# A change to a kernel

A Trainium2 kernel in raw Bass for eight cores. Each change is traced through the code before it is run; then its result is given, and at the end why.

## The inputs

From the reference program:

~~~python
kernel_name = 'mk_recurrent_d1_jaxref_2048_0c05b8'
def setup_inputs(seed: int = 0):
    np.random.seed(seed)
    _w = jnp.asarray
    def _L0_attn_setup():
        import jax, jax.numpy as jnp
        import numpy as np
        B, N, E = (4, 4096, 2048)
        H_DIM = 2048
        HEADS = 16
        DH = H_DIM // HEADS
        LN_EPS = 1e-05
        def _heads(t):
            b, n, _ = t.shape
            return t.reshape(b, n, HEADS, DH).transpose(0, 2, 1, 3)
        def _layernorm(x, g, b):
            mu = jnp.mean(x, axis=-1, keepdims=True)
            var = jnp.mean(jnp.square(x - mu), axis=-1, keepdims=True)
            return (x - mu) * jax.lax.rsqrt(var + LN_EPS) * g + b
        key = jax.random.key(seed)
        ks = jax.random.split(key, 10)
        s = 1.0 / np.sqrt(E)
        so = 1.0 / np.sqrt(H_DIM)
        return {'x': jax.random.normal(ks[0], (B, N, E), jnp.float32), 'Wqk': jax.random.normal(ks[1], (E, H_DIM), jnp.float32) * s, 'bqk': jnp.zeros((H_DIM,), jnp.float32), 'Wv': jax.random.normal(ks[2], (E, H_DIM), jnp.float32) * s, 'bv': jnp.zeros((H_DIM,), jnp.float32), 'Wu': jax.random.normal(ks[3], (E, H_DIM), jnp.float32) * s, 'bu': jnp.zeros((H_DIM,), jnp.float32), 'Wo': jax.random.normal(ks[4], (H_DIM, E), jnp.float32) * so, 'bo': jnp.zeros((E,), jnp.float32), 'ln_g': jnp.ones((H_DIM,), jnp.float32), 'ln_b': jnp.zeros((H_DIM,), jnp.float32)}
    _L0_attn_in = _L0_attn_setup()
    def _L0_ffn_setup():
        import jax, jax.numpy as jnp
        import numpy as np
        E = 8
        TOP_K = 2
        D = 2048
        F_E = 8192 // E
        EPS = 1e-06
        SCALE = E / TOP_K
        key = jax.random.key(seed)
        ks = jax.random.split(key, 6)
        B, S = (2, 2048)
        std = 0.02
        return {'hidden_states': jax.random.normal(ks[0], (B, S, D), jnp.float32), 'router_w': jax.random.normal(ks[1], (E, D), jnp.float32) * std, 'norm_w': jnp.ones((D,), jnp.float32), 'gate_w': jax.random.normal(ks[2], (E, D, F_E), jnp.float32) * std, 'up_w': jax.random.normal(ks[3], (E, D, F_E), jnp.float32) * std, 'down_w': jax.random.normal(ks[4], (E, F_E, D), jnp.float32) * std}
    _L0_ffn_in = _L0_ffn_setup()
    _d = {
        "L0_attn_x": _L0_attn_in["x"],
        "L0_attn_Wqk": _L0_attn_in["Wqk"],
        "L0_attn_bqk": _L0_attn_in["bqk"],
        "L0_attn_Wv": _L0_attn_in["Wv"],
        "L0_attn_bv": _L0_attn_in["bv"],
        "L0_attn_Wu": _L0_attn_in["Wu"],
        "L0_attn_bu": _L0_attn_in["bu"],
        "L0_attn_Wo": _L0_attn_in["Wo"],
        "L0_attn_bo": _L0_attn_in["bo"],
        "L0_attn_ln_g": _L0_attn_in["ln_g"],
        "L0_attn_ln_b": _L0_attn_in["ln_b"],
        "L0_ffn_router_w": _L0_ffn_in["router_w"],
        "L0_ffn_norm_w": _L0_ffn_in["norm_w"],
        "L0_ffn_gate_w": _L0_ffn_in["gate_w"],
        "L0_ffn_up_w": _L0_ffn_in["up_w"],
        "L0_ffn_down_w": _L0_ffn_in["down_w"],
    }
    _x0 = _d["L0_attn_x"]
    _d["L0_attn_x"] = jax.random.normal(jax.random.fold_in(jax.random.key(seed), 1), (8, 4096, 2048), dtype=_x0.dtype)
    del _x0
    return _d
~~~

## The kernel

This version passes the check below. Parts that the changes do not touch are left out, as marked.

~~~python
import numpy as np
import concourse.bass as bass
import concourse.mybir as mybir
from concourse.bass_utils import run_bass_kernel_spmd
F32 = mybir.dt.float32
BF16 = mybir.dt.bfloat16
I32 = mybir.dt.int32
AF = mybir.ActivationFunctionType
ALU = mybir.AluOpType
AX = mybir.AxisListType
NCORES = 8
D = 2048
SEQ = 4096
NT = SEQ // 128
KC = D // 128
# ... lines 16 to 18 left out
QVP = 8
NPASS = QVP + 4
NP = NT // 2
QVPAIRS = QVP * NP
PAIRS = NPASS * NP
BIG = 16
SMALL = 7
NTILE = BIG + SMALL
ORDER = sum([[2 * j, 2 * j + 1, BIG + j] for j in range(SMALL)], []) + [2 * SMALL, 2 * SMALL + 1]
NSUB = [4 if k < BIG else 2 for k in ORDER]
# ... lines 29 to 39 left out
XNT, W1, W0, XA, WK = 0, 131072, 147456, 163840, 188416
# ... lines 41 to 47 left out
YS = [(i, DN[i] + NSUB[i] * dc) for i in range(NTILE) for dc in range(4)]
WO_AT = sorted([(i, 8) for i in range(1, NTILE - 1) if NSUB[i] == 4] + [(1, 10), (4, 10)])
# ... lines 50 to 54 left out
def y_turn(group):
    count = [0] * 4
    for i, first in YS:
        s = (first // 2) % 4
        count[s] += 1
        if first <= group < first + NSUB[i]:
# ... lines 61 to 69 stand in the diff
        return nc.dram_tensor(name, shape, F32, kind="ExternalInput").ap()
    x_d = ext("x", [SEQ, D])
    wqk_d = ext("wqk", [D, D])
# ... lines 73 to 78 left out
    bo_d = ext("bo", [D])
    lng_d = ext("lng", [D])
    lnb_d = ext("lnb", [D])
    rw_d = ext("rw", [NE, D])
    nw_d = ext("nw", [D])
    gw_d = ext("gw", [NE, D, FE])
    uw_d = ext("uw", [NE, D, FE])
    dw_d = ext("dw", [NE, FE, D])
# ... lines 87 to 93 stand in the diff
    wall3 = wall.rearrange("(e p k) (c f) -> e k p c f", e=NE, p=128, k=CHUNKS, c=FC)
    def sb(name, shape, dtype):
        return nc.alloc_sbuf_tensor(name, shape, dtype).ap()
    def at(name, off, shape, dtype):
        return nc.alloc_sbuf_tensor_at(name, shape, dtype, offset=SB_END - REGION + off).ap()
    id_bf = sb("id_bf", [128, 128], BF16)
    id_f32 = sb("id_f32", [128, 128], F32)
    iot = sb("iot", [128, 128], F32)
    tri = sb("tri", [128, 128], BF16)
    ones_sq = sb("ones_sq", [128, 128], BF16)
    ones_f = sb("ones_f", [128, 32], F32)
    neg_half = sb("neg_half", [128, NT], F32)
    pos_half = sb("pos_half", [128, NT], F32)
    rwnT = sb("rwnT", [128, KC * 8], BF16)
# ... lines 108 to 111 left out
    rstd = sb("rstd", [128, 2], F32)
    lg_all = sb("lg_all", [128, NT * 8], F32)
    i_row = sb("i_row", [128, 128], F32)
    i_col = sb("i_col", [128, 1], F32)
    thr = sb("thr", [128, 16], F32)
    w8 = sb("w8", [128, 8], F32)
    i16 = sb("i16", [128, 16], F32)
    j8 = sb("j8", [128, 8], F32)
    pj8 = sb("pj8", [128, 8], F32)
    p12 = sb("p12", [128, 1], F32)
    cw = sb("cw", [128, 2 * NT], F32)
    slot_i = sb("slot_i", [128, 2 * NT], I32)
    widx = sb("widx", [128, NTILE], I32)
    tokidx = sb("tokidx", [128, TABC], I32)
# ... lines 126 to 133 stand in the diff
    nw8 = at("nw8", XNT + 4096 * 26, [8, D], F32)
    w_f32 = at("w_f32", XNT + 4096 * 8, [128, KC * 512], F32)
    x_sb = [at(f"x{i}", o, [128, D], F32)
            for i, o in enumerate((XA, XA + 8192, XNT + 4096 * 28, XNT + 4096 * 30))]
    xn_sb = [at(f"xn{i}", XA + 16384 + 4096 * i, [128, D], BF16) for i in range(2)]
    qvf = at("qvf", WK, [128, 1024], F32)
    el = at("el", WK + 4096, [128, 512], F32)
    q_bf = [at(f"q{i}", WK + 6144 + 1024 * i, [128, 512], BF16) for i in range(2)]
# ... lines 142 to 148 stand in the diff
    r_eq = rt_tile("r_eq", 1)
    r_m1 = rt_tile("r_m1", 2)
    r_m2 = rt_tile("r_m2", 3)
# ... lines 152 to 191 left out
    xgT = [at(f"xgT{i}", 49152 + 16384 * i, [128, KC * 512], BF16) for i in range(2)]
    wo_sb = at("wo", 81920, [128, KC * D], BF16)
    xg = at("xg", W0, [128, 4 * D], BF16)
    aT = [at(f"aT{i}", XA + 8192 * i, [128, FC * 512], BF16) for i in range(2)]
    sg = [at(f"sg{i}", XA + 16384 + 2048 * i, [128, 512], F32) for i in range(2)]
    yb = at("yb", WK, [128, 8 * 512], F32)
    x_t = [at(f"xt{i}", 8192 * i, [128, D], F32) for i in range(2)]
    y1 = [at("y1_0", 16384, [128, D], F32), at("y1_1", 24576, [128, D], F32), at("y1_2", WK, [128, D], F32)]
    y2 = [at("y2_0", 32768, [128, D], F32), at("y2_1", 40960, [128, D], F32)]
    m_sb = at("m", 49152, [128, D], F32)
# ... lines 202 to 211 stand in the diff
    def bank(i):
        return PS[:, 512 * i:512 * (i + 1)]
    def bank_bf(i):
        return PSB[:, 1024 * i:1024 * (i + 1)]
    kv_ps = bank(4)[:, 0:256]
    qt_ps = bank_bf(7)[:, 0:512]
    def lg_ps(t):
        o = 256 + 8 * (t % 2)
        return bank(7)[:, o:o + 8]
    sem = nc.alloc_semaphore
    def two(name):
        return [sem(f"{name}{i}") for i in range(2)]
    const_rdy, id_rdy, rwn_rdy, rwT_mm, rwT_rdy = (
        sem("const_rdy"), sem("id_rdy"), sem("rwn_rdy"), sem("rwT_mm"), sem("rwT_rdy"))
    rw_ld, wf_ld, wf_rdy = sem("rw_ld"), two("wf_ld"), sem("wf_rdy")
    x_ld = [sem(f"x_ld{i}") for i in range(4)]
    xn_st, w_ld, b_ld, conv = two("xn_st"), two("w_ld"), two("b_ld"), two("conv")
    st_rdy, mv_rdy, ve_rdy, rstd_rdy = sem("st_rdy"), sem("mv_rdy"), sem("ve_rdy"), sem("rstd_rdy")
    xn_rdy, xt_mm, xt_ev = sem("xn_rdy"), sem("xt_mm"), sem("xt_ev")
    mm_done, lg_mm, lg_ev = sem("mm_done"), sem("lg_mm"), sem("lg_ev")
# ... lines 232 to 238 stand in the diff
    xgt_mm, xgt_ev = sem("xgt_mm"), sem("xgt_ev")
# ... lines 240 to 256 stand in the diff
            slot, _, before = x_slot(t)
            if before >= 0:
                sp.wait_ge(xn_rdy, before + 1)
            sp.dma_start(out=x_sb[slot], in_=x_d[128 * t:128 * (t + 1), :]
                         ).then_inc(x_ld[slot], 16)
        def store_xn(t):
            sp.wait_ge(xn_rdy, t + 1)
            sp.dma_start(out=xn_s[128 * t:128 * (t + 1), :], in_=xn_sb[t % 2]
                         ).then_inc(xn_st[t % 2], 16)
        def load_bias(g):
            if g >= 2:
                sp.wait_ge(qv_ev, NP * (g - 1))
            b = bias[g % 2]
            if g < QVP:
                c = slice(256 * g, 256 * (g + 1))
                sp.dma_start(out=b[:, 0:256], in_=bqk_d[c].partition_broadcast(128)
                             ).then_inc(b_ld[g % 2], 16)
                sp.dma_start(out=b[:, 256:512], in_=bv_d[c].partition_broadcast(128)
                             ).then_inc(b_ld[g % 2], 16)
# ... lines 276 to 281 stand in the diff
            sp.wait_ge(qt_ev, P + 1)
            sp.dma_start(out=qt_s[2 * j:2 * j + 2, :, 256 * g:256 * (g + 1)].rearrange("t p n -> p t n"),
                         in_=qt_sb[P % 2].rearrange("p (t n) -> p t n", t=2)
                         ).then_inc(qt_st[P % 2], 16)
        def load_first_columns(h):
            w = w_f32.rearrange("p (c n) -> p c n", c=KC)[:, 8 * h:8 * (h + 1), :]
            for wd, o in ((wqk_d, 0), (wv_d, 256)):
                sp.dma_start(out=w[:, :, o:o + 256],
# ... lines 290 to 295 left out
        sp.dma_start(out=rw_sb, in_=rw_d).then_inc(rw_ld, 16)
        sp.dma_start(out=nw8, in_=nw_d.partition_broadcast(8)).then_inc(rw_ld, 16)
# ... lines 298 to 308 left out
        for P in range(QVPAIRS):
            g, j = divmod(P, NP)
# ... lines 311 to 318 left out
        for P in range(QVPAIRS, PAIRS):
            g, j = divmod(P, NP)
            if P == QVPAIRS:
# ... lines 322 to 332 stand in the diff
            sp.dma_start(out=qt_t[t % 2], in_=qt_s[t]).then_inc(qtt_ld[t % 2], 16)
# ... lines 334 to 340 stand in the diff
            sp.dma_start(out=x_t[t % 2], in_=x_d[128 * t:128 * (t + 1), :]
                         ).then_inc(xt_ld[t % 2], 16)
# ... lines 343 to 357 stand in the diff
                first_of_output()
            for dc in range(4):
                k = DN[i] + n * dc
                sp.wait_ge(y_ev, k + n)
                sp.dma_start(
                    out=y_s[SLOT0[i]:SLOT0[i] + 128 * n, 512 * dc:512 * (dc + 1)
                            ].rearrange("(j p) d -> p j d", p=128),
                    in_=yb[:, 512 * (k % 8):512 * (k % 8 + n)].rearrange("p (j d) -> p j d", j=n)
                ).then_inc(y_st[y_turn(k)[0]], 16)
        sp.wait_ge(dn_mm, DN[NTILE])
        load_qt(2)
# ... lines 369 to 385 stand in the diff
                gp.wait_ge(mm_done, NP * (g - 1))
            w = w_sb[g % 2].rearrange("p (c n) -> p c n", c=KC)
            if g < QVP:
# ... lines 389 to 392 left out
            else:
                k = g - QVP
# ... lines 395 to 397 left out
        def convert(i):
            e, k = divmod(i, CHUNKS)
# ... lines 400 to 409 left out
        def gather_x(i):
            n, c0 = NSUB[i], SLOT0[i] // 128
            if i == 0:
                gp.wait_ge(tok_rdy, 1)
                gp.wait_ge(mm_done, NP * (NPASS - 1))
                for k in range(2):
                    gp.wait_ge(xn_st[k], 16 * (NT // 2))
            else:
                gp.wait_ge(xgt_mm, XG[i])
            for j in range(n):
                gp.indirect_dma_start(
                    out=xg[:, D * j:D * (j + 1)], out_offset=None, in_=xn_s,
                    in_offset=bass.IndirectOffsetOnAxis(ap=tokidx[:, c0 + j:c0 + j + 1], axis=0)
                ).then_inc(xg_ld, 16)
        gp.memset(neg_half, -0.5)
# ... lines 425 to 431 stand in the diff
        gp.iota(w8, [[-1, 8]], base=8, channel_multiplier=0, allow_small_or_imprecise_dtypes=True)
        gp.iota(i16, [[1, 16]], channel_multiplier=0, allow_small_or_imprecise_dtypes=True)
        gp.iota(j8, [[1, 8]], channel_multiplier=0, allow_small_or_imprecise_dtypes=True)
        gp.iota(pj8, [[1, 4], [0, 2]], base=16, channel_multiplier=0,
                allow_small_or_imprecise_dtypes=True)
        gp.iota(p12, [[0, 1]], channel_multiplier=CHUNKS, allow_small_or_imprecise_dtypes=True)
        gp.iota(iot, [[1, 128]], channel_multiplier=-1, allow_small_or_imprecise_dtypes=True
                ).then_inc(const_rdy)
        def row_scale(t):
            gp.wait_ge(mv_rdy, t + 1)
            s = slice(t % 2, t % 2 + 1)
# ... lines 443 to 455 left out
        for P in range(NP, PAIRS - 8):
# ... lines 457 to 459 left out
            if P == QVPAIRS:
# ... lines 461 to 464 left out
                gp.tensor_tensor(r_rr, r_ra, r_rb, ALU.mult).then_inc(rr_step)
# ... lines 466 to 471 left out
        def gather_w(i, k):
            c = CHUNKS * i + k
            if c < RING:
                gp.wait_ge(mm_done, NP * (NPASS - 1) + c + 1)
# ... lines 476 to 487 left out
            gp.wait_ge(conv[i], 16 * (NPIECE // 2))
        for i in range(NTILE):
            for k in range(CHUNKS):
# ... lines 491 to 498 stand in the diff
                        gp.wait_ge(mm_done, PAIRS)
                    gp.dma_start(out=wo_sb[:, D * c:D * (c + 1)], in_=wo_d[128 * c:128 * (c + 1), :]
                                 ).then_inc(wo_ld, 16)
        def gather_y(t):
            if t >= 3:
                gp.wait_ge(t4_rdy, 4 * (t - 2))
            gp.indirect_dma_start(
                out=y1[t % 3], out_offset=None, in_=y_s,
                in_offset=bass.IndirectOffsetOnAxis(ap=slot_i[:, t:t + 1], axis=0)
            ).then_inc(y1_ld[t % 3], 16)
            if t >= 2:
                gp.wait_ge(yc_rdy, t - 1)
            gp.indirect_dma_start(
                out=y2[t % 2], out_offset=None, in_=y_s,
                in_offset=bass.IndirectOffsetOnAxis(ap=slot_i[:, NT + t:NT + t + 1], axis=0)
            ).then_inc(y2_ld[t % 2], 16)
        def row_scale3(t):
            gp.wait_ge(mv3_rdy, t + 1)
            s = slice(t % 2, t % 2 + 1)
            gp.tensor_scalar_add(ve3[:, s], mv3[:, 2 * (t % 2) + 1:2 * (t % 2) + 2], LN_EPS
# ... lines 519 to 543 stand in the diff
        ve.tensor_single_scalar(id_f32, iot, 0.0, ALU.is_equal)
        ve.tensor_single_scalar(tri, iot, 0.0, ALU.is_gt).then_inc(id_rdy)
        def row_stats(t):
# ... lines 547 to 555 left out
        def normalise(t):
            ve.wait_ge(rstd_rdy, t + 1)
            if t >= 2:
                ve.wait_ge(xt_mm, 2 * (t - 1))
                ve.wait_ge(xn_st[t % 2], 16 * (t // 2))
            ve.tensor_scalar(xn_sb[t % 2], x_sb[x_slot(t)[0]], mv_all[:, 2 * t:2 * t + 1],
                             rstd[:, t % 2:t % 2 + 1], ALU.subtract, ALU.mult).then_inc(xn_rdy)
        def evacuate(P):
            g, j = divmod(P, NP)
            b0 = 2 * (P % 2)
            ve.wait_ge(mm_done, P + 1)
            if j == 0:
                ve.wait_ge(b_ld[g % 2], b_target(g))
# ... lines 569 to 574 stand in the diff
                             ALU.add).then_inc(qv_ev)
        q_part = qvf.rearrange("p (i n) -> p i n", i=2)[:, :, 0:256]
        el3 = el.rearrange("p (i n) -> p i n", i=2)
        def q_transposed(P):
            g, j = divmod(P, NP)
            ve.wait_ge(kvt_mm, P + 1)
            if P >= 2:
                ve.wait_ge(qt_st[P % 2], 16 * (P // 2))
            ve.tensor_copy(qt_sb[P % 2], qt_ps).then_inc(qt_ev)
            if j == NP - 1:
                ve.tensor_copy(kv_bf[:, 256 * g:256 * (g + 1)], kv_ps).then_inc(kv_ev)
        def copy_logits(j):
            ve.wait_ge(lg_mm, j + 1)
            ve.tensor_copy(lg_all[:, 16 * j:16 * j + 16], bank(7)[:, 256:272]).then_inc(lg_ev)
# ... lines 589 to 594 left out
        def route(step):
            if step == 0:
                for i in range(2):
                    ve.wait_ge(xn_st[i], 16 * (NT // 2))
                var = mv_all.rearrange("p (t k) -> p t k", k=2)[:, :, 1]
                ve.tensor_single_scalar(r_a, var, LN_EPS, ALU.add).then_inc(rt)
                ve.tensor_scalar(r_b, var, 1.0 + RMS_EPS, LN_EPS * RMS_EPS, ALU.mult, ALU.add
                                 ).then_inc(rt)
            elif step == 1:
                ve.wait_ge(rr_step, 3)
                ve.wait_ge(lg_ev, NP)
# ... lines 606 to 612 left out
            elif step == 2:
# ... lines 614 to 618 left out
                ve.scalar_tensor_tensor(lg, r_m1, -1e30, lg, ALU.mult, ALU.add).then_inc(rt)
# ... lines 620 to 633 left out
            elif step == 4:
                ve.wait_ge(ex_done, 1)
                ve.tensor_single_scalar(r_mw, r_e, 1.0, ALU.add).then_inc(rt)
# ... lines 637 to 639 left out
                ve.tensor_single_scalar(cw[:, 0:NT], r_mw, MOE_SCALE, ALU.mult).then_inc(rt)
                ve.wait_ge(rt, 19)
                ve.tensor_mul(cw[:, NT:2 * NT], cw[:, 0:NT], r_e).then_inc(rt)
            elif step == 5:
                ve.wait_ge(rk_mm, 1)
                ve.tensor_copy(r_cs.rearrange("p (e t) -> p e t", e=8),
                               bank(6)[:, 0:256].rearrange("p (t e) -> p e t", e=8)).then_inc(rt)
# ... lines 647 to 654 left out
                ve.tensor_tensor(t_e(r_rank), t_e(bank(5)[:, 0:256]),
                                 r_cs.rearrange("p (e t) -> p t e", e=8), ALU.add).then_inc(rt)
            elif step == 6:
# ... lines 658 to 667 left out
                ve.scalar_tensor_tensor(r_sg, r_na, -2.0, r_c, ALU.mult, ALU.add).then_inc(rt)
                ve.tensor_tensor_scan(r_cA, ones_f[:, 0:8], r_na, 0.0, ALU.mult, ALU.add).then_inc(rt)
                ve.wait_ge(rt, 35)
                ve.tensor_tensor_scan(r_cS, ones_f[:, 0:8], r_sg, 0.0, ALU.mult, ALU.add).then_inc(rt)
                ve.wait_ge(rt, 37)
            elif step == 7:
                ve.tensor_sub(r_b1, r_cA, r_na).then_inc(rt)
                ve.tensor_scalar(r_ov[:, 0:1], r_cA[:, 7:8], -16.0, 0.0, ALU.add, ALU.max).then_inc(rt)
                ve.wait_ge(rt, 39)
                ve.tensor_single_scalar(r_ov[:, 0:1], r_ov[:, 0:1], 2.0, ALU.mult).then_inc(rt)
                ve.tensor_single_scalar(r_ov[:, 1:2], r_cA[:, 7:8], 2.0, ALU.mult).then_inc(rt)
                ve.tensor_single_scalar(r_b1, r_b1, 512.0, ALU.mult).then_inc(rt)
# ... lines 680 to 682 left out
                ve.tensor_single_scalar(r_a512, r_na, 512.0, ALU.mult).then_inc(rt)
                ve.wait_ge(rt, 44)
            elif step == 8:
                ve.tensor_single_scalar(r_g, r_si, float(SMALL), ALU.is_ge).then_inc(rt)
                ve.tensor_scalar(r_t, r_si, -1.0, -2.0 * BIG, ALU.mult, ALU.add).then_inc(rt)
                ve.wait_ge(rt, 46)
                ve.scalar_tensor_tensor(r_t, r_t, r_ov[:, 1:2], r_g, ALU.add, ALU.mult).then_inc(rt)
                ve.wait_ge(rt, 47)
                ve.scalar_tensor_tensor(r_t, r_t, 2.0 * BIG, r_si, ALU.add, ALU.add).then_inc(rt)
                ve.wait_ge(rt, 48)
                ve.scalar_tensor_tensor(r_db, r_t, 256.0, r_a512, ALU.mult, ALU.subtract).then_inc(rt)
# ... lines 694 to 696 left out
            elif step == 9:
# ... lines 698 to 700 left out
                ve.tensor_tensor(t_e(r_slot), t_e(r_rank), over_t(r_b1), ALU.add).then_inc(rt)
# ... lines 702 to 718 left out
            elif step == 11:
# ... lines 720 to 732 left out
                ve.tensor_scalar(r_cS, r_cS, r_ov[:, 0:1], None, ALU.add).then_inc(tile_rt)
# ... lines 734 to 749 left out
            elif step == 13:
# ... lines 751 to 753 left out
                ve.tensor_scalar(widx, r_ex[:, 0:NTILE], p12, None, ALU.add).then_inc(widx_rdy)
        def slot_rows(n):
# ... lines 756 to 759 left out
            for k in range(4):
# ... lines 761 to 764 left out
                ve.tensor_scalar(oh_hi[n % 2][:, o:o + TABC], i_row[:, 0:TABC], r_hif[:, c:c + 1],
                                 float(c % NT), ALU.is_equal, ALU.mult)
                i = ve.tensor_scalar(oh_hi[n % 2][:, o + TABC:o + 2 * TABC], i_row[:, 0:TABC],
                                     r_hif[:, c:c + 1], i_col, ALU.is_equal, ALU.mult)
            i.then_inc(oh_rdy)
        def slot_tokens():
            ve.wait_ge(tok_mm, NT // 2)
            ve.tensor_copy(r_tk, bank(4)[:, 0:2 * TABC]).then_inc(tile_rt)
# ... lines 773 to 778 stand in the diff
        normalise(1)
        row_stats(2)
# ... lines 781 to 787 left out
        for P in range(PAIRS):
            g, j = divmod(P, NP)
            if 1 <= P <= NP:
                copy_logits(P - 1)
            evacuate(P)
            if P == 0:
                ve.wait_ge(rwT_mm, 1)
                ve.tensor_copy(rwnT, bank(7)[:, 0:128]).then_inc(rwT_rdy)
            if g < QVP:
# ... lines 797 to 803 left out
                if P >= 2:
                    ve.wait_ge(kvt_mm, P - 1)
                ve.scalar_tensor_tensor(q_bf[P % 2].rearrange("p (i n) -> p i n", i=2), el3, -1.0,
                                        q_part, ALU.add, ALU.max).then_inc(q_rdy)
# ... lines 808 to 812 left out
            else:
                if P == QVPAIRS:
                    q_transposed(P - 1)
                if P < QVPAIRS + 14:
                    route(P - QVPAIRS)
                elif P < QVPAIRS + 14 + NT // 2:
# ... lines 819 to 824 stand in the diff
                ve.wait_ge(mv3_rdy, t)
            for q in range(4):
                i = ve.bn_stats(st3[:, 6 * q:6 * q + 6], bank(q))
# ... lines 828 to 869 stand in the diff
                ve.wait_ge(sg_rdy, FC * i + fc + 1)
                if fc == 0 and i >= 2:
                    ve.wait_ge(dn_mm, DN[i - 1])
                ve.tensor_mul(aT[i % 2][:, n * fc:n * (fc + 1)], sg[fc % 2][:, 0:n],
                              bank(2 + fc % 2)[:, 0:n]).then_inc(at_rdy)
            for dc in range(4):
                for j in range(NSUB[i]):
                    k = DN[i] + dc * NSUB[i] + j
                    ve.wait_ge(dn_mm, k + 1)
                    if k >= 8:
                        s, turns = y_turn(k - 8)
                        ve.wait_ge(y_st[s], 16 * turns)
                    ve.tensor_copy(yb[:, 512 * (k % 8):512 * (k % 8 + 1)], bank(4 + k % 2)).then_inc(y_ev)
                    if i == NTILE - 1:
                        group = dc * NSUB[i] + j
# ... lines 885 to 925 stand in the diff
            se.activation(xnT[:, D * t + 1024 * h:D * t + 1024 * (h + 1)], bank_bf(5 + h), AF.Identity
                          ).then_inc(xt_ev)
        def copy_xg(i, k):
            j, h = divmod(k, 2)
            n = 128 * NSUB[i]
            se.wait_ge(xgt_mm, XG[i] + k + 1)
            if i >= 2 and k == 0:
                se.wait_ge(gu_mm, FC * (i - 1))
            dst = xgT[i % 2][:, 0:KC * n].rearrange("p (c n) -> p c n", c=KC)
            se.activation(dst[:, 8 * h:8 * (h + 1), 128 * j:128 * (j + 1)],
                          bank_bf(6 + h).rearrange("p (c n) -> p c n", c=8), AF.Identity
                          ).then_inc(xgt_ev)
        v_part = qvf.rearrange("p (i n) -> p i n", i=2)[:, :, 256:512]
        def cast_columns(k):
            if k % 2 == 0:
                se.wait_ge(wf_ld[k // 2], 32)
            s = slice(2048 * k, 2048 * (k + 1))
            se.activation(w_sb[0][:, s], w_f32[:, s], AF.Identity).then_inc(wf_rdy)
# ... lines 944 to 947 left out
        for P in range(PAIRS):
# ... lines 949 to 954 left out
            if g < QVP:
                se.wait_ge(el_rdy, P + 1)
                se.activation(el, el, AF.Exp).then_inc(exp_done)
                if P >= 2:
                    se.wait_ge(kvt_mm, P - 1)
                se.activation(v_bf[P % 2].rearrange("p (i n) -> p i n", i=2), v_part, AF.Silu
                              ).then_inc(v_rdy)
            else:
                if P == QVPAIRS + 4:
# ... lines 964 to 974 stand in the diff
                    copy_xg(0, P - (PAIRS - 8))
        for i in range(NTILE):
            n = 128 * NSUB[i]
            for fc in range(FC):
                f = FC * i + fc
                se.wait_ge(gu_mm, f + 1)
                if f >= 2:
                    se.wait_ge(at_rdy, f - 1)
                se.activation(sg[fc % 2][:, 0:n], bank(fc % 2)[:, 0:n], AF.Silu).then_inc(sg_rdy)
            if i + 1 < NTILE:
                for k in range(2 * NSUB[i + 1]):
                    copy_xg(i + 1, k)
        def scale_y(t):
            se.wait_ge(y1_ld[t % 3], 16 * (t // 3 + 1))
            se.activation(y1[t % 3], y1[t % 3], AF.Identity, scale=cw[:, t:t + 1]).then_inc(y1_rdy)
        def silu_y(t):
            se.wait_ge(yc_rdy, t + 1)
            se.activation(y1[t % 3], y1[t % 3], AF.Silu).then_inc(sgy_rdy)
        def copy_zt(t):
            for h in range(2):
                se.wait_ge(zt_mm, 2 * t + h + 1)
                if t >= 2:
# ... lines 997 to 1026 stand in the diff
            for c in range(KC):
                mm = pe.transpose(bank(7)[:, 8 * c:8 * (c + 1)], rw_sb[:, 128 * c:128 * (c + 1)],
                                  id_f32[0:8, 0:8])
# ... lines 1030 to 1058 left out
        def kv_and_qt(P):
            g, j = divmod(P, NP)
            pe.wait_ge(q_rdy, P + 1)
            pe.wait_ge(v_rdy, P + 1)
# ... lines 1063 to 1077 left out
            mm.then_inc(kvt_mm)
# ... lines 1079 to 1090 left out
        for P in range(PAIRS):
# ... lines 1092 to 1110 left out
            if P == QVPAIRS + 5:
                pe.wait_ge(rt, 16)
                pe.matmul(bank(5)[:, 0:256], tri, r_mask, start=True, stop=True)
                pe.matmul(bank(6)[:, 0:256], ones_sq, r_mask, start=True, stop=True).then_inc(rk_mm)
            if QVPAIRS + 15 <= P < QVPAIRS + 15 + NT // 2:
                n = P - QVPAIRS - 15
                pe.wait_ge(oh_rdy, n + 1)
                if n == 0:
                    pe.wait_ge(kv_ev, QVP)
# ... lines 1120 to 1128 left out
        def attend(t):
            if t == 0:
                pe.wait_ge(kv_ev, QVP)
            pe.wait_ge(qtt_ld[t % 2], 16 * (t // 2 + 1))
            if t >= 1:
                pe.wait_ge(m1_rdy, t)
            for h in range(16):
                s = slice(128 * h, 128 * (h + 1))
                mm = pe.matmul(PS[:, s], qt_t[t % 2][:, s], kv_bf[:, s], start=True, stop=True)
            mm.then_inc(att_mm)
        def transpose_z(t):
            pe.wait_ge(z_rdy, t + 1)
            for h in range(2):
                if t >= 1:
                    pe.wait_ge(zt_ev, 2 * t - 1 + h)
                for k in range(8):
                    c = 8 * h + k
                    mm = pe.transpose(bank_bf(6 + h)[:, 128 * k:128 * (k + 1)],
                                      z_bf[:, 128 * c:128 * (c + 1)], id_bf)
                mm.then_inc(zt_mm)
# ... lines 1149 to 1163 stand in the diff
        for i in range(NTILE):
            n = 128 * NSUB[i]
            pe.wait_ge(xgt_ev, XG[i + 1])
            for fc in range(FC):
# ... lines 1168 to 1175 left out
                for c in range(KC):
# ... lines 1177 to 1185 left out
            group = 0
            if i + 1 < NTILE:
                transpose_xg(i + 1, 0)
                transpose_xg(i + 1, 1)
                group = 2
# ... lines 1191 to 1193 left out
            for dc in range(4):
# ... lines 1195 to 1197 left out
                for j in range(NSUB[i]):
                    k = DN[i] + dc * NSUB[i] + j
                    if k >= 2:
                        pe.wait_ge(y_ev, k - 1)
                    for c in range(FC):
                        if k == DN[i]:
                            pe.wait_ge(at_rdy, FC * i + c + 1)
                        mm = pe.matmul(bank(4 + k % 2), aT[i % 2][:, n * c + 128 * j:n * c + 128 * (j + 1)],
                                       w[:, 512 * c:512 * (c + 1)], start=(c == 0), stop=(c == FC - 1))
                    mm.then_inc(dn_mm)
                    if i == NTILE - 1 and dc * NSUB[i] + j == 13:
                        transpose_z(0)
                    if i + 1 < NTILE and group < 2 * NSUB[i + 1]:
# ... lines 1211 to 1217 stand in the diff
                attend(t + 1)
            combine(t, 0)
            combine(t, 1)
# ... lines 1221 to 1224 left out
    tile_rt, widx_rdy = sem("tile_rt"), sem("widx_rdy")
# ... lines 1226 to 1258 left out
~~~

## The check

Each version is built for the chip and then run in the instruction-level simulator with its race detector on. The run must end, and the outputs must be finite and agree with the reference within bounds. A version can fail by a data race, a semaphore race, a deadlock, NaN or inf, wrong values, a read of memory that it has not written, or a refusal by the build. The simulator fills memory that was never written with NaN and refuses most reads of bytes that still belong to an earlier tile.

## Change 1, to the kernel above

~~~diff
--- before.py
+++ after.py
@@ -61,9 +61,11 @@
             return s, count[s]
 Y_STORED = [sum((first // 2) % 4 == s for _, first in YS) for s in range(4)]
 def w_target(g):
-    return b_target(g) - 32 * (g % 2 == 0)
+    if g < QVP:
+        return 32 * (g // 2 + g % 2)
+    return 32 * (QVP // 2 - 1 + g % 2) + 16 * ((g - QVP) // 2 + 1)
 def b_target(g):
-    return 32 * (g // 2 + 1) if g < QVP else 16 * QVP + 16 * ((g - QVP) // 2 + 1)
+    return 32 * (g // 2 + 1) if g < QVP else 16 * QVP + 48 * ((g - QVP) // 2 + 1)
 def build():
     nc = bass.Bass("TRN2", target_bir_lowering=False, dynamic_dma_scratch_size=8192)
     def ext(name, shape):
@@ -87,7 +89,8 @@
     out_d = nc.dram_tensor("out", [SEQ, D], F32, kind="ExternalOutput").ap()
     xn_s = nc.dram_tensor("xn_s", [SEQ, D], BF16, kind="Internal").ap()
     qt_s = nc.dram_tensor("qt_s", [NT, 128, D], BF16, kind="Internal").ap()
-    u_s = nc.dram_tensor("u_s", [NT, 128, D], BF16, kind="Internal").ap()
+    ug_s = nc.dram_tensor("ug_s", [NT, 128, D], BF16, kind="Internal").ap()
+    ub_s = nc.dram_tensor("ub_s", [NT, 128, D], BF16, kind="Internal").ap()
     y_s = nc.dram_tensor("y_s", [SLOTS, D], F32, kind="Internal").ap()
     wall = nc.dram_tensor("wall", [NE * 128 * CHUNKS, 4096], BF16, kind="Internal").ap()
     wall4 = wall.rearrange("(e p k) (c f) -> e k p c f", e=NE, p=128, k=CHUNKS, c=16)
@@ -126,8 +129,7 @@
     mv3 = sb("mv3", [128, 4], F32)
     ve3 = sb("ve3", [128, 2], F32)
     rs3 = sb("rs3", [128, 2], F32)
-    ones_row = sb("ones_row", [1, 128], BF16)
-    bo_r = sb("bo_r", [1, D], BF16)
+    gb1 = sb("gb1", [128, 1024], F32)
     xnT = at("xnT", XNT, [128, NT * D], BF16)
     w_sb = [at("w0", W0, [128, KC * 512], BF16), at("w1", W1, [128, KC * 512], BF16)]
     rw_sb = at("rw_sb", XNT + 4096 * 24, [8, D], F32)
@@ -142,7 +144,9 @@
     v_bf = [at(f"v{i}", WK + 8192 + 1024 * i, [128, 512], BF16) for i in range(2)]
     qt_sb = [at(f"qt{i}", WK + 10240 + 1024 * i, [128, 512], BF16) for i in range(2)]
     bias = [at(f"bias{i}", WK + 12288 + 2048 * i, [128, 512], F32) for i in range(2)]
-    u_bf = [at(f"u{i}", XA + 20480 + 2048 * i, [128, 1024], BF16) for i in range(2)]
+    ug_bf = [at(f"ug{i}", XA + 20480 + 2048 * i, [128, 1024], BF16) for i in range(2)]
+    ub_bf = [at(f"ub{i}", WK + 8192 + 2048 * i, [128, 1024], BF16) for i in range(2)]
+    gb = [gb1, at("gb0", WK + 4096, [128, 1024], F32)]
     def rt_tile(name, k, n=256):
         return at(name, XA + 1024 * k, [128, n], F32)
     lg = rt_tile("lg", 0)
@@ -202,10 +206,11 @@
     zT = [at(f"zT{i}", 57344 + 4096 * i, [128, D], BF16) for i in range(2)]
     qt_t = [at(f"qtt{i}", 65536 + 4096 * i, [128, D], BF16) for i in range(2)]
     z_bf = at("z", 73728, [128, D], BF16)
-    u_t = [at("ut0", 77824, [128, D], BF16), at("ut1", XA + 20480, [128, D], BF16)]
-    g_rep = at("g_rep", W0, [128, D], F32)
-    b_rep = at("b_rep", W0 + 8192, [128, D], F32)
-    o_t = [at(f"o{i}", XA + 8192 * i, [128, D], F32) for i in range(2)]
+    ug_t = [at("ugt0", 77824, [128, D], BF16), at("ugt1", XA + 20480, [128, D], BF16)]
+    ub_t = [at(f"ubt{i}", W0 + 8192 + 4096 * i, [128, D], BF16) for i in range(2)]
+    bo_rep = at("bo_rep", W0, [128, D], F32)
+    o_t = [at("o0", XA, [128, D], F32), at("o1", XA + 8192, [128, D], F32),
+           at("o2", WK + 8192, [128, D], F32)]
     st3 = at("st3", XA + 16384, [128, 24], F32)
     PS = nc.alloc_psum_tensor("PS", [128, 4096], F32).ap()
     PSB = PS.bitcast(BF16)
@@ -232,7 +237,7 @@
     qv_ev, el_rdy, exp_done, q_rdy, v_rdy = (
         sem("qv_ev"), sem("el_rdy"), sem("exp_done"), sem("q_rdy"), sem("v_rdy"))
     kvt_mm, kv_ev, qt_ev = sem("kvt_mm"), sem("kv_ev"), sem("qt_ev")
-    qt_st, u_st = two("qt_st"), two("u_st")
+    qt_st, u_st, ug_rdy = two("qt_st"), two("u_st"), sem("ug_rdy")
     rt, rr_step, rk_mm, ex_done = sem("rt"), sem("rr_step"), sem("rk_mm"), sem("ex_done")
     oh_rdy, tok_mm, tok_rdy = sem("oh_rdy"), sem("tok_mm"), sem("tok_rdy")
     xg_ld, r_ld = sem("xg_ld"), [sem(f"r_ld{i}") for i in range(RING)]
@@ -240,17 +245,16 @@
     gu_mm, sg_rdy, at_rdy, dn_mm, y_ev = (
         sem("gu_mm"), sem("sg_rdy"), sem("at_rdy"), sem("dn_mm"), sem("y_ev"))
     y_st, wo_ld = [sem(f"y_st{i}") for i in range(4)], sem("wo_ld")
-    bo_ld, rep_ld = sem("bo_ld"), sem("rep_ld")
-    qtt_ld, ut_ld, xt_ld, out_st = two("qtt_ld"), two("ut_ld"), two("xt_ld"), two("out_st")
+    bo_ld = sem("bo_ld")
+    qtt_ld, ut_ld, xt_ld = two("qtt_ld"), two("ut_ld"), two("xt_ld")
+    out_st = [sem(f"out_st{i}") for i in range(3)]
     y1_ld, y2_ld = [sem(f"y1_ld{i}") for i in range(3)], two("y2_ld")
-    s_kept = sem("s_kept")
+    s_ev = sem("s_ev")
     att_mm, st3_rdy, mv3_rdy, ve3_rdy, rs3_rdy = (
         sem("att_mm"), sem("st3_rdy"), sem("mv3_rdy"), sem("ve3_rdy"), sem("rs3_rdy"))
-    m1_rdy, m2_rdy, z_rdy, zt_mm, zt_ev = (
-        sem("m1_rdy"), sem("m2_rdy"), sem("z_rdy"), sem("zt_mm"), sem("zt_ev"))
+    m1_rdy, z_rdy, zt_mm, zt_ev = sem("m1_rdy"), sem("z_rdy"), sem("zt_mm"), sem("zt_ev")
     y1_rdy, yc_rdy, sgy_rdy, s_mm, t4_rdy, o_rdy = (
         sem("y1_rdy"), sem("yc_rdy"), sem("sgy_rdy"), sem("s_mm"), sem("t4_rdy"), sem("o_rdy"))
-    KEPT = 2
     ROUTED = 59
     def sync_program(sp):
         def load_x(t):
@@ -276,6 +280,15 @@
             else:
                 c = slice(512 * (g - QVP), 512 * (g - QVP + 1))
                 sp.dma_start(out=b, in_=bu_d[c].partition_broadcast(128)
+                             ).then_inc(b_ld[g % 2], 16)
+                if g == QVP + 1:
+                    sp.wait_ge(kvt_mm, QVPAIRS)
+                elif g >= QVP + 2:
+                    sp.wait_ge(ug_rdy, NP * (g - 1 - QVP))
+                w = gb[g % 2]
+                sp.dma_start(out=w[:, 0:512], in_=lng_d[c].partition_broadcast(128)
+                             ).then_inc(b_ld[g % 2], 16)
+                sp.dma_start(out=w[:, 512:1024], in_=lnb_d[c].partition_broadcast(128)
                              ).then_inc(b_ld[g % 2], 16)
         def store_qt(P):
             g, j = divmod(P, NP)
@@ -322,11 +335,12 @@
                 store_qt(P - 1)
             if j == 1 and g < NPASS - 1:
                 load_bias(g + 1)
-            sp.wait_ge(v_rdy, P + 1)
+            sp.wait_ge(ug_rdy, P - QVPAIRS + 1)
             c = 512 * (g - QVP)
-            sp.dma_start(out=u_s[2 * j:2 * j + 2, :, c:c + 512].rearrange("t p n -> p t n"),
-                         in_=u_bf[P % 2].rearrange("p (t n) -> p t n", t=2)
-                         ).then_inc(u_st[P % 2], 16)
+            for u_d, u in ((ug_s, ug_bf), (ub_s, ub_bf)):
+                sp.dma_start(out=u_d[2 * j:2 * j + 2, :, c:c + 512].rearrange("t p n -> p t n"),
+                             in_=u[P % 2].rearrange("p (t n) -> p t n", t=2)
+                             ).then_inc(u_st[P % 2], 16)
         def load_qt(t):
             if t >= 2:
                 sp.wait_ge(att_mm, t - 1)
@@ -334,7 +348,8 @@
         def load_u(t):
             if t >= 2:
                 sp.wait_ge(z_rdy, t - 1)
-            sp.dma_start(out=u_t[t % 2], in_=u_s[t]).then_inc(ut_ld[t % 2], 16)
+            sp.dma_start(out=ug_t[t % 2], in_=ug_s[t]).then_inc(ut_ld[t % 2], 16)
+            sp.dma_start(out=ub_t[t % 2], in_=ub_s[t]).then_inc(ut_ld[t % 2], 16)
         def load_xt(t):
             if t >= 2:
                 sp.wait_ge(o_rdy, 4 * (t - 1))
@@ -343,15 +358,14 @@
         def first_of_output():
             for i in range(2):
                 sp.wait_ge(qt_st[i], 16 * (QVPAIRS // 2))
-                sp.wait_ge(u_st[i], 16 * (4 * NP // 2))
+                sp.wait_ge(u_st[i], 32 * (4 * NP // 2))
             sp.wait_ge(gu_mm, FC * (NTILE - 1))
             sp.wait_ge(xgt_mm, XG[NTILE])
             load_qt(0)
             load_qt(1)
             load_u(0)
             load_u(1)
-            sp.dma_start(out=g_rep, in_=lng_d.partition_broadcast(128)).then_inc(rep_ld, 16)
-            sp.dma_start(out=b_rep, in_=lnb_d.partition_broadcast(128)).then_inc(rep_ld, 16)
+            sp.dma_start(out=bo_rep, in_=bo_d.partition_broadcast(128)).then_inc(bo_ld, 16)
         for i in range(NTILE):
             n = NSUB[i]
             if i == NTILE - 1:
@@ -369,17 +383,20 @@
         load_u(2)
         load_xt(0)
         load_xt(1)
+        load_qt(3)
+        load_u(3)
         for t in range(NT):
-            if t + 3 < NT:
-                load_qt(t + 3)
-                load_u(t + 3)
-            sp.wait_ge(o_rdy, 4 * (t + 1))
-            sp.dma_start(out=out_d[128 * t:128 * (t + 1), :], in_=o_t[t % 2]
-                         ).then_inc(out_st[t % 2], 16)
+            if t + 4 < NT:
+                load_qt(t + 4)
+                load_u(t + 4)
+            for c, quarters in ((slice(0, D), 4),) if t < NT - 1 else ((slice(0, 1536), 3), (slice(1536, D), 4)):
+                sp.wait_ge(o_rdy, 4 * t + quarters)
+                sp.dma_start(out=out_d[128 * t:128 * (t + 1), c], in_=o_t[t % 3][:, c]
+                             ).then_inc(out_st[t % 3], 16)
             if t + 2 < NT:
                 load_xt(t + 2)
-        for i in range(2):
-            sp.wait_ge(out_st[i], 16 * (NT // 2))
+        for i in range(3):
+            sp.wait_ge(out_st[i], 16 * (len(range(i, NT, 3)) + (i == (NT - 1) % 3)))
     def gpsimd_program(gp):
         def load_w(g):
             if g >= 2:
@@ -425,7 +442,6 @@
         gp.memset(pos_half, 0.5)
         gp.memset(ones_f, 1.0)
         gp.memset(ones_sq, 1.0)
-        gp.memset(ones_row, 1.0)
         gp.iota(i_row, [[1, 128]], channel_multiplier=0, allow_small_or_imprecise_dtypes=True)
         gp.iota(i_col, [[0, 1]], channel_multiplier=1, allow_small_or_imprecise_dtypes=True)
         gp.iota(thr, [[256, 16]], channel_multiplier=0, allow_small_or_imprecise_dtypes=True)
@@ -491,8 +507,6 @@
                 gather_w(i, k)
                 if k == 4 and i + 1 < NTILE:
                     gather_x(i + 1)
-                if k == 8 and i == NTILE - 2:
-                    gp.dma_start(out=bo_r, in_=bo_d.rearrange("(o d) -> o d", o=1)).then_inc(bo_ld, 16)
                 if (i, k) in WO_AT:
                     c = WO_AT.index((i, k))
                     if c == 0:
@@ -519,25 +533,34 @@
                                  ).then_inc(ve3_rdy)
             gp.wait_ge(ve3_rdy, t + 1)
             gp.tensor_tensor(rs3[:, s], ve3[:, s], neg_half[:, 0:1], ALU.pow).then_inc(rs3_rdy)
-        row_scale3(0)
-        row_scale3(1)
-        for s in range(4):
-            gp.wait_ge(y_st[s], 16 * Y_STORED[s])
-        gather_y(0)
-        gather_y(1)
-        for t in range(NT):
-            if t == 0:
-                row_scale3(2)
-            elif 2 <= t < NT - 1:
-                row_scale3(t + 1)
-            if t + 2 < NT:
-                gather_y(t + 2)
+        def add_x(t):
+            gp.wait_ge(xt_ld[t % 2], 16 * (t // 2 + 1))
+            if t < NT - 1:
+                gp.wait_ge(t4_rdy, 4 * (t + 1))
+                gp.tensor_add(o_t[t % 3], o_t[t % 3], x_t[t % 2]).then_inc(o_rdy, 4)
+                return
             for dc in range(4):
                 c = slice(512 * dc, 512 * (dc + 1))
                 gp.wait_ge(t4_rdy, 4 * t + dc + 1)
-                if dc == 0:
-                    gp.wait_ge(xt_ld[t % 2], 16 * (t // 2 + 1))
-                gp.tensor_add(o_t[t % 2][:, c], o_t[t % 2][:, c], x_t[t % 2][:, c]).then_inc(o_rdy)
+                gp.tensor_add(o_t[t % 3][:, c], o_t[t % 3][:, c], x_t[t % 2][:, c]).then_inc(o_rdy)
+        row_scale3(0)
+        for t in range(NT):
+            if t + 1 < NT:
+                row_scale3(t + 1)
+            if t == 0:
+                for s in range(4):
+                    gp.wait_ge(y_st[s], 16 * Y_STORED[s])
+                gather_y(0)
+            if t + 1 < NT:
+                gather_y(t + 1)
+            if t == 2:
+                add_x(0)
+            elif t == 3:
+                add_x(1)
+                add_x(2)
+            elif t >= 4:
+                add_x(t - 1)
+        add_x(NT - 1)
     def vector_program(ve):
         ve.wait_ge(const_rdy, 1)
         ve.tensor_single_scalar(id_bf, iot, 0.0, ALU.is_equal)
@@ -569,6 +592,8 @@
             if P >= 1:
                 ve.wait_ge(v_rdy, P)
                 ve.wait_ge(q_rdy, min(P, QVPAIRS))
+            if P > QVPAIRS:
+                ve.wait_ge(ug_rdy, P - QVPAIRS)
             ve.tensor_tensor(qvf.rearrange("p (i n) -> p i n", i=2),
                              PS[:, 512 * b0:512 * (b0 + 2)].rearrange("p (i n) -> p i n", i=2),
                              bias[g % 2].unsqueeze(1).to_broadcast([128, 2, 512]),
@@ -773,6 +798,23 @@
             ve.wait_ge(tile_rt, 14)
             ve.scalar_tensor_tensor(tokidx, r_tk[:, 0:TABC], 128.0, r_tk[:, TABC:2 * TABC],
                                     ALU.mult, ALU.add).then_inc(tok_rdy)
+        def scale_u(P):
+            g, j = divmod(P, NP)
+            ve.wait_ge(v_rdy, P + 1)
+            if P == QVPAIRS:
+                ve.wait_ge(xn_st[1], 16 * (NT // 2))
+                ve.wait_ge(kvt_mm, QVPAIRS)
+            elif P == QVPAIRS + 1:
+                for i in range(2):
+                    ve.wait_ge(qt_st[i], 16 * (QVPAIRS // 2))
+            else:
+                ve.wait_ge(u_st[P % 2], 32 * ((P - QVPAIRS) // 2))
+            u = qvf.rearrange("p (i n) -> p i n", i=2)
+            for out, c in ((ug_bf, 0), (ub_bf, 512)):
+                i = ve.tensor_tensor(out[P % 2].rearrange("p (i n) -> p i n", i=2), u,
+                                     gb[g % 2][:, c:c + 512].unsqueeze(1).to_broadcast([128, 2, 512]),
+                                     ALU.mult)
+            i.then_inc(ug_rdy)
         row_stats(0)
         normalise(0)
         row_stats(1)
@@ -819,6 +861,7 @@
                     slot_rows(P - QVPAIRS - 14)
                 elif P == QVPAIRS + 15 + NT // 2:
                     slot_tokens()
+                scale_u(P)
         def row_stats3(t):
             ve.wait_ge(att_mm, t + 1)
             if t >= 1:
@@ -828,42 +871,45 @@
             i.then_inc(st3_rdy)
             ve.wait_ge(st3_rdy, t + 1)
             ve.bn_aggr(mv3[:, 2 * (t % 2):2 * (t % 2) + 2], st3).then_inc(mv3_rdy)
-        def scale_g(t):
-            if t == 0:
-                ve.wait_ge(rep_ld, 32)
+        def norm_g(t):
             ve.wait_ge(mv3_rdy, t + 1)
+            ve.wait_ge(ut_ld[t % 2], 32 * (t // 2 + 1))
             if t >= 1:
                 ve.wait_ge(z_rdy, t)
-            ve.scalar_tensor_tensor(m_sb, PS[:, 0:2048], mv3[:, 2 * (t % 2):2 * (t % 2) + 1], g_rep,
+            ve.scalar_tensor_tensor(m_sb, PS[:, 0:2048], mv3[:, 2 * (t % 2):2 * (t % 2) + 1], ug_t[t % 2],
                                     ALU.subtract, ALU.mult).then_inc(m1_rdy)
-        def shift_b(t):
+        def norm_b(t):
             ve.wait_ge(m1_rdy, t + 1)
             ve.wait_ge(rs3_rdy, t + 1)
-            ve.scalar_tensor_tensor(m_sb, m_sb, rs3[:, t % 2:t % 2 + 1], b_rep, ALU.mult, ALU.add
-                                    ).then_inc(m2_rdy)
-        def gate_u(t):
-            ve.wait_ge(m2_rdy, t + 1)
-            ve.wait_ge(ut_ld[t % 2], 16 * (t // 2 + 1))
             if t >= 1:
                 ve.wait_ge(zt_mm, 2 * t)
-            ve.tensor_mul(z_bf, m_sb, u_t[t % 2]).then_inc(z_rdy)
+            ve.scalar_tensor_tensor(z_bf, m_sb, rs3[:, t % 2:t % 2 + 1], ub_t[t % 2], ALU.mult, ALU.add
+                                    ).then_inc(z_rdy)
         def add_y(t):
             ve.wait_ge(y1_rdy, t + 1)
             ve.wait_ge(y2_ld[t % 2], 16 * (t // 2 + 1))
             ve.scalar_tensor_tensor(y1[t % 3], y2[t % 2], cw[:, NT + t:NT + t + 1], y1[t % 3],
                                     ALU.mult, ALU.add).then_inc(yc_rdy)
-        def gate_s(t, dc):
+        def add_bo(t, dc):
             ve.wait_ge(s_mm, 4 * t + dc + 1)
-            if dc == 0:
-                ve.wait_ge(sgy_rdy, t + 1)
-                if t >= 2:
-                    ve.wait_ge(out_st[t % 2], 16 * (t // 2))
+            if t == 0 and dc == 0:
+                ve.wait_ge(bo_ld, 16)
+            if t == 2 and dc == 0:
+                for s in range(4):
+                    ve.wait_ge(y_st[s], 16 * Y_STORED[s])
+            if t >= 3 and dc == 0:
+                ve.wait_ge(out_st[t % 3], 16 * (t // 3))
             c = slice(512 * dc, 512 * (dc + 1))
-            ve.tensor_mul(o_t[t % 2][:, c], bank(4 + dc % 2), y1[t % 3][:, c]).then_inc(t4_rdy)
-        def gate_kept(t):
-            ve.wait_ge(s_kept, 4 * (t + 1))
+            ve.tensor_add(o_t[t % 3][:, c], bank(4 + dc % 2), bo_rep[:, c]).then_inc(s_ev)
+        def gate(t):
             ve.wait_ge(sgy_rdy, t + 1)
-            ve.tensor_mul(o_t[t], o_t[t], y1[t % 3]).then_inc(t4_rdy, 4)
+            ve.wait_ge(s_ev, 4 * (t + 1))
+            ve.tensor_mul(o_t[t % 3], o_t[t % 3], y1[t % 3]).then_inc(t4_rdy, 4)
+        def gate_quarter(t, dc):
+            ve.wait_ge(sgy_rdy, t + 1)
+            ve.wait_ge(s_ev, 4 * t + dc + 1)
+            c = slice(512 * dc, 512 * (dc + 1))
+            ve.tensor_mul(o_t[t % 3][:, c], o_t[t % 3][:, c], y1[t % 3][:, c]).then_inc(t4_rdy)
         for i in range(NTILE):
             n = 128 * NSUB[i]
             for fc in range(FC):
@@ -885,41 +931,36 @@
                         if group == 1:
                             row_stats3(0)
                         elif group == 4:
-                            scale_g(0)
+                            norm_g(0)
                         elif group == 7:
-                            shift_b(0)
-                        elif group == 10:
-                            gate_u(0)
-        row_stats3(1)
-        scale_g(1)
-        shift_b(1)
-        gate_u(1)
-        row_stats3(2)
-        scale_g(2)
-        shift_b(2)
-        gate_u(2)
-        for t in range(KEPT):
-            add_y(t)
-            gate_kept(t)
-        for t in range(KEPT, NT):
-            if t + 1 < NT:
-                row_stats3(t + 1)
-                scale_g(t + 1)
-            if t == KEPT:
-                shift_b(t + 1)
-                gate_u(t + 1)
+                            norm_b(0)
+        for t in range(NT - 1):
+            row_stats3(t + 1)
+            norm_g(t + 1)
+            add_bo(t, 0)
+            norm_b(t + 1)
+            add_bo(t, 1)
+            if t == 1:
+                add_y(0)
+            elif t >= 2:
+                gate(t - 1 if t > 2 else 0)
+            add_bo(t, 2)
+            if t == 2:
+                gate(1)
+            if t >= 1:
                 add_y(t)
-            gate_s(t, 0)
-            if KEPT < t < NT - 1:
-                shift_b(t + 1)
-            gate_s(t, 1)
-            if KEPT < t < NT - 1:
-                gate_u(t + 1)
-                add_y(t + 1)
-            gate_s(t, 2)
-            gate_s(t, 3)
-            if t == KEPT:
-                add_y(t + 1)
+            add_bo(t, 3)
+        t = NT - 1
+        add_bo(t, 0)
+        add_y(t)
+        add_bo(t, 1)
+        gate(t - 1)
+        gate_quarter(t, 0)
+        gate_quarter(t, 1)
+        add_bo(t, 2)
+        gate_quarter(t, 2)
+        add_bo(t, 3)
+        gate_quarter(t, 3)
     def scalar_program(se):
         def copy_xt(t, h):
             se.wait_ge(xt_mm, 2 * t + h + 1)
@@ -964,11 +1005,7 @@
                     se.wait_ge(rt, 11)
                     se.activation(r_e, r_e, AF.Exp).then_inc(ex_done)
                 se.wait_ge(qv_ev, P + 1)
-                if P == QVPAIRS:
-                    se.wait_ge(xn_st[1], 16 * (NT // 2))
-                if P >= QVPAIRS + 2:
-                    se.wait_ge(u_st[P % 2], 16 * ((P - QVPAIRS) // 2))
-                se.activation(u_bf[P % 2], qvf, AF.Silu).then_inc(v_rdy)
+                se.activation(qvf, qvf, AF.Silu).then_inc(v_rdy)
                 if P >= PAIRS - 8:
                     if P == PAIRS - 8:
                         se.wait_ge(mm_done, PAIRS - 8)
@@ -997,30 +1034,18 @@
                     se.wait_ge(s_mm, 4 * (t - 1))
                 se.activation(zT[t % 2][:, 1024 * h:1024 * (h + 1)], bank_bf(6 + h), AF.Identity
                               ).then_inc(zt_ev)
-        def keep_s(t, dc):
-            se.wait_ge(s_mm, 4 * t + dc + 1)
-            se.activation(o_t[t][:, 512 * dc:512 * (dc + 1)], bank(4 + dc % 2), AF.Identity).then_inc(s_kept)
         copy_zt(0)
-        keep_s(0, 0)
-        keep_s(0, 1)
-        keep_s(0, 2)
         copy_zt(1)
-        keep_s(0, 3)
-        keep_s(1, 0)
         scale_y(0)
         scale_y(1)
-        keep_s(1, 1)
-        keep_s(1, 2)
         silu_y(0)
         copy_zt(2)
-        keep_s(1, 3)
         silu_y(1)
-        scale_y(2)
-        silu_y(2)
-        for t in range(KEPT, NT - 1):
-            scale_y(t + 1)
-            copy_zt(t + 1)
-            silu_y(t + 1)
+        for t in range(2, NT):
+            scale_y(t)
+            if t + 1 < NT:
+                copy_zt(t + 1)
+            silu_y(t)
     def tensor_program(pe):
         def transpose_router():
             pe.wait_ge(rwn_rdy, 1)
@@ -1149,15 +1174,12 @@
         def combine(t, dc):
             if dc == 0:
                 pe.wait_ge(zt_ev, 2 * t + 2)
-            if 2 <= 4 * t + dc < 4 * KEPT + 2:
-                pe.wait_ge(s_kept, 4 * t + dc - 1)
-            elif 4 * t + dc >= 2:
-                pe.wait_ge(t4_rdy, 4 * t + dc - 1)
+            if 4 * t + dc >= 2:
+                pe.wait_ge(s_ev, 4 * t + dc - 1)
             c0 = 512 * dc
-            pe.matmul(bank(4 + dc % 2), ones_row, bo_r[:, c0:c0 + 512], start=True, stop=False)
             for c in range(KC):
                 mm = pe.matmul(bank(4 + dc % 2), zT[t % 2][:, 128 * c:128 * (c + 1)],
-                               wo_sb[:, D * c + c0:D * c + c0 + 512], start=False, stop=(c == KC - 1))
+                               wo_sb[:, D * c + c0:D * c + c0 + 512], start=(c == 0), stop=(c == KC - 1))
             mm.then_inc(s_mm)
         pe.wait_ge(qv_ev, PAIRS)
         pe.wait_ge(tok_rdy, 1)
@@ -1211,7 +1233,6 @@
                         transpose_xg(i + 1, group)
                         group += 1
         pe.wait_ge(wo_ld, 16 * KC)
-        pe.wait_ge(bo_ld, 16)
         pe.wait_ge(y_ev, DN[NTILE])
         for t in range(NT):
             if t + 1 < NT:
~~~

### Trace

1. The hunks in diff order.
- `w_target`/`b_target`: targets of `w_ld` and `b_ld`.
- DRAM: `u_s` becomes `ug_s` and `ub_s`.
- SBUF: `ones_row` and `bo_r` go, `gb1` comes. New placed tiles are `ug_bf`, `ub_bf` (WK+8192), `gb`, `ug_t`, `ub_t`, `bo_rep` and a third `o_t`.
- Semaphores: `ug_rdy` and `s_ev` are new, `out_st` grows to three; `s_kept`, `m2_rdy` and `rep_ld` go.
- Sync: LN gain and bias ride with `load_bias`, two u stores per pair, `first_of_output`, output loop.
- GpSimd: memset and bias load removed, `add_x`, new loop.
- Vector: `scale_u`, `norm_g`, `norm_b`, `add_bo`, `gate`, new order.
- Scalar: Silu in place on `qvf`, `keep_s` removed.
- Tensor: no bias matmul, `start=(c == 0)`.

2. Targets. The old `w_target` at g=8 is 144-32=112, and the new one is 32*3+16=112. At g=9 both give 144, and at g=7 both give 128. `b_target(8)` is 128+48=176: four earlier groups of 32, then three DMAs. These agree.

3. Does the `gb` load hit live bytes? `gb[0]` is the dedicated `gb1`, used by g=8 and 10. `gb[1]` lies at WK+4096..8192 over `el` and `q_bf`, and its first load (g=9) waits `kvt_mm` 128, after every q product. g=10 waits `ug_rdy` 16 and g=11 waits 32, the last readers of each slot. `evacuate` waits `b_ld` at j=0, before `scale_u` on the same engine. Closed. In space, `gb1` takes 4096 bytes against 256+4096 removed.

4. `scale_u`, first trips. P=128 writes `ug_bf[0]` in the old `xn_sb[1]` bytes after `xn_st[1]` 256, and `ub_bf[0]` over `v_bf` after `kvt_mm` 128. P=129 writes `ub_bf[1]` at WK+10240 over `qt_sb`, after both `qt_st` reach 1024. P=130 waits `u_st[0]` 32, which is both stores of P=128. P=191 waits `u_st[1]` at 32*31=992, so the last pair's stores are not covered here. `qvf` is safe: `evacuate` waits `ug_rdy` before overwriting it, and `scale_u` waits `v_rdy` P+1.

5. Who covers the last two stores of `ub_bf`? The DMAs for P=190 and P=191 read WK+8192..10240 and WK+10240..12288. They bring `u_st[0]` and `u_st[1]` to 1024. The only waits for that value are in `first_of_output`, `sp.wait_ge(u_st[i], 32 * (4 * NP // 2))`, on the sync queue at i == NTILE-1 = 22.

6. Who next writes those bytes? `yb` is `at("yb", WK, [128, 8 * 512], F32)`: slot k occupies WK+2048*k, so k=4 is WK+8192..10240 and k=5 is WK+10240..12288, exactly `ub_bf[0]` and `ub_bf[1]`. In tile 0 (n=4), k=4 is dc=1, j=0. Before `ve.tensor_copy(yb[:, 512 * (k % 8)...` the vector engine waits `dn_mm` 5; `if k >= 8` skips the `y_st` wait. Its earlier waits in the tile loop are `sg_rdy` and `dn_mm`.

7. Can a chain carry the order? `dn_mm` comes from the tensor engine, whose printed waits are `qv_ev`, `tok_rdy`, `xgt_ev`, `at_rdy` and `y_ev`. `xgt_ev` comes from scalar copies after gathers that wait `xn_st`, `mm_done` and `tok_rdy`. No printed link contains `u_st` at 1024. The next sync DMA is the tile 0 store after `y_ev` 4, which the vector engine waits for only at k=8. So even if completion on the sync queue were in order, k=4 and k=5 would remain unordered against the reads.
Some gather and matmul lines are left out; no printed line gives them a reason to wait on `u_st`.

8. Did the old layout have this pairing? The old `u_bf` lay at XA+20480..24576. `aT` and `sg` end at XA+20480, so its last stores met nothing until `ut1`, loaded after the `u_st` waits. The old `qt_sb` also lies under slot 5, but later u stores from the same queue were waited on by the scalar engine. The Trainium skill's DMA page says such queue order does not establish write completion; here the move places the very last stores under `yb`, with no later wait at all.

9. Opening of the output phase. `bo_rep` (W0..8192) and `ub_t` (W0+8192..16384) overlay `xg`; their loads follow `xgt_mm` XG[NTILE]. `norm_g(0)` waits `ut_ld[0]` 32, both loads. `norm_b` computes (s-mu)*ug*rs+ub with ug=u*g and ub=u*b, the same formula as before. Its write of `z_bf` waits `zt_mm` 2t. `norm_g` takes one PSUM tensor, so it is legal.

10. Combine and first trips. `start=(c == 0)` replaces the bias matmul as the group's start, and `add_bo` adds `bo_rep` after `bo_ld` 16. Bank reuse waits `s_ev` 4t+dc-1, the evacuation two quarters earlier. At t=0, `norm_b(1)` needs `rs3_rdy` 2, which GpSimd gives before blocking on `y_st`. At t=1, `add_y(0)` releases `gather_y(2)`. At t=2, `gate(0)` and `gate(1)` release `gather_y(3)` and `gather_y(4)`.

11. Middle and last trips. At t=10 GpSimd does `row_scale3(11)`, then `gather_y(11)` waits `t4_rdy` 36 (`gate(8)`, previous vector iteration) and `yc_rdy` 10; `add_x(9)` waits `gate(9)` in iteration 10. `add_bo(10,0)` waits `out_st[1]` 48, the stores of tiles 1, 4 and 7. No cycle appears. Tile 31 stores 1536 then 512 columns on `out_st[1]`, and the final target is 16*(11+1) for that slot, 176 and 160 for the others.

12. Third `o_t` slot: WK+8192..16384 overlaps `yb` slots 4 to 7. `add_bo(2,0)` waits every `y_st` total first; later turns of the slot wait for the out stores of three tiles back. Closed. This overlay received its wait; the one in step 6 did not.

13. Weighing. Arithmetic, counts and progress hold. The fault is the sync DMA reading `ub_bf` for P=190/191 against the vector write of `yb` slots 4 and 5 in tile 0, with no visible order. In time they are likely far apart, so values would probably be right, but a detector that judges by semaphores should report it. The remaining doubt is an unseen wait or a detector that needs actual overlap. The forecast is a data race.

Verdict before the run: it fails with a data race (chance of passing: 25 in 100).

### Result

The version failed with a data race.

~~~text
RaceCondition: Single-core race (core 0)
WRITE(yb_129) without proper synchronization with prior op READ(ub0_67) that updates u_st0 to 1024, but this WRITE only waited on u_st0 >= 992. The prior op is SDMA packets on HWDGE queue of SP (qSPDynamicHW) engines 0,1,2,3,4,5,6,7,8,9,10,11,12,13,14,15 (#351 on engine 0).
Prior Instruction I-770 :  SP DMACopy out=[dt.bfloat16@ub_s_set+7341568:[[2048, 128], [262144, 2], [1, 512]]] in=[dt.bfloat16@ub0_67_set:[[1024, 128], [512, 2], [1, 512]]] queue=qSPDynamicHW mode=Copy oob_is_err=True cce_op=AluOpType.bypass single_packet=False ant_dge_precooked=True  update:S[u_st0]+=16
Current Instruction I-6109 : DVE TensorCopy out=[dt.float32@yb_129_set+2048:[[4096, 128], [1, 512]]] in=[dt.float32@PS_set+2048:[[4096, 128], [1, 512]]]  update:S[y_ev]++1
~~~

## Trying a fix

Steps 5 and 6 found this. yb_129_set+2048 is slot 4, over ub_bf[0]; the prior read is P=190's ub store, which brings u_st0 to 1024, while scale_u(190) waited only for 992. Slot 5 has the same slip with u_st1, so both first writes need 1024.

~~~diff
--- before.py
+++ after.py
@@ -923,4 +923,6 @@
                     k = DN[i] + dc * NSUB[i] + j
                     ve.wait_ge(dn_mm, k + 1)
+                    if k in (4, 5):
+                        ve.wait_ge(u_st[k % 2], 32 * (4 * NP // 2))
                     if k >= 8:
                         s, turns = y_turn(k - 8)
~~~

Slots 4 and 5 coincide with ub_bf[0] and ub_bf[1], whose stores total 64 increments of 16 each, or 1024. Their issue needs only ug_rdy, already raised by the same vector engine, so no cycle arises. Later rounds follow these waits in program order. No space or semaphore is added. The remaining risk is a second race or stall in the reordered output phase, where the traced counts agree. Chance of passing: 83 in 100.

The patched version passed the check.

The run confirms that the two waits remove the report and that no other fault showed; the slot 5 wait was not tested alone, and the patched version was not run on a chip. It cures the fault, giving up the freedom to fill slots 4 and 5 during the last stores. Moving `ub_bf` is another place. "needs only ug_rdy" is false: `load_bias` puts waits on `qv_ev` and `kvt_mm` earlier in that queue. Those counts are all raised before the tile loop, so there is still no cycle. The 64 increments on each `u_st[i]` are not those of the `ub_bf[i]` stores alone: 32 come from `ug_bf[i]` and 32 from `ub_bf[i]`.

## Why change 1 failed

The rule: an engine's write over bytes that a DMA on the sync queue reads needs a semaphore wait, direct or through a chain, that puts it after the read, and the full increment marks a finished DMA (the Trainium skill's DMA page); the detector applies it.

Before the change, `u_bf` at XA+20480 kept the last u stores clear of `yb`.

On a chip nothing orders the failing version's pair either; whether the store is still reading when tile 0's results are copied depends on timing (not run).

The trace in hindsight. The forecast was right, and by the real cause, which steps 4 to 7 found. The message names the pair at slot 4; the pair at slot 5, which steps 5 to 7 also give, is in no message. Step 7 leaned partly on gather and matmul lines that are left out; the message's "only waited on u_st0 >= 992" settles that doubt. Step 7's list of the tensor engine's printed waits is incomplete: `kv_and_qt`, for one, also waits for `q_rdy` and `v_rdy`. Step 8's remark about write completion does not bear on this pair, in which the DMA reads and the engine writes. Its "no later wait at all" is false as well: `first_of_output` waits for 1024, as step 5 says, but only at the last tile and so too late for slots 4 and 5 of tile 0. Step 13's "likely far apart" is a guess about timing, and no run shows it. The counts of steps 2, 3 and 9 to 12 stand when recounted, and the patched version keeps those lines unaltered.

To carry over. When a staging buffer moves onto bytes that a later phase reuses, check that the new writer's engine waits, directly or through a chain of semaphores, for the last DMAs reading it; waits inside the rotation stop one turn per slot short of the end.
